# Ordering of PSUM bank pW between the attention output path and the next K/V projection in a hand-synchronised attention plus MoE pipeline

A Trainium2 kernel in raw Bass, reviewed for correctness before it was run.

## The reference

~~~python
import numpy as np
import jax
import jax.numpy as jnp
def _softmax(x, axis=-1):
    return jax.nn.softmax(x, axis=axis)
def _gelu(x):
    return jax.nn.gelu(x, approximate=True)
def _silu(x):
    return jax.nn.silu(x)
def _sigmoid(x):
    return jax.nn.sigmoid(x)
def _layernorm(x, axis=-1, eps=1e-05):
    m = jnp.mean(x, axis=axis, keepdims=True)
    v = jnp.var(x, axis=axis, keepdims=True)
    return (x - m) / jnp.sqrt(v + eps)
def _scatter_add(tgt, idx, src, axis=0):
    return tgt.at[idx].add(src)
def _segment_sum(src, seg, n):
    return jax.ops.segment_sum(src, seg, n)
kernel_name = 'mk_seq_postln_d1_jaxref_r8_2f11e6'
def setup_inputs(seed: int=0):
    np.random.seed(seed)
    _w = jnp.asarray
    def _L0_attn_setup():
        import jax, jax.numpy as jnp
        import numpy as np
        EMBED = 128
        WIN = 128
        NUM_HEADS = 16
        HQ = 16
        HKV = 4
        HEAD_DIM = EMBED // NUM_HEADS
        G = HQ // HKV
        key = jax.random.key(seed)
        k = jax.random.split(key, 5)
        B, S = (1, 256)
        x = jax.random.normal(k[0], (B, S, EMBED), dtype=jnp.float32)
        Wq = jax.random.normal(k[1], (HQ * HEAD_DIM, EMBED), dtype=jnp.float32) * 0.02
        Wk = jax.random.normal(k[2], (HKV * HEAD_DIM, EMBED), dtype=jnp.float32) * 0.02
        Wv = jax.random.normal(k[3], (HKV * HEAD_DIM, EMBED), dtype=jnp.float32) * 0.02
        Wo = jax.random.normal(k[4], (EMBED, HQ * HEAD_DIM), dtype=jnp.float32) * 0.02
        return {'x': x, 'Wq': Wq, 'Wk': Wk, 'Wv': Wv, 'Wo': Wo}
    _L0_attn_in = _L0_attn_setup()
    def _L0_ffn_setup():
        import jax, jax.numpy as jnp
        import numpy as np
        TOP_K = 2
        key = jax.random.key(seed)
        ks = jax.random.split(key, 5)
        B, T, D, E, F = (2, 256, 128, 8, 256)
        scale_d = 1.0 / np.sqrt(D)
        scale_f = 1.0 / np.sqrt(F)
        return {'x': jax.random.normal(ks[0], (B, T, D), jnp.float32), 'kernel_router_DE': jax.random.normal(ks[1], (D, E), jnp.float32) * scale_d, 'kernel_gating_EDF': jax.random.normal(ks[2], (E, D, F), jnp.float32) * scale_d, 'kernel_up_EDF': jax.random.normal(ks[3], (E, D, F), jnp.float32) * scale_d, 'kernel_down_EFD': jax.random.normal(ks[4], (E, F, D), jnp.float32) * scale_f}
    _L0_ffn_in = _L0_ffn_setup()
    _d = {'L0_attn_x': _L0_attn_in['x'], 'L0_attn_Wq': _L0_attn_in['Wq'], 'L0_attn_Wk': _L0_attn_in['Wk'], 'L0_attn_Wv': _L0_attn_in['Wv'], 'L0_attn_Wo': _L0_attn_in['Wo'], 'L0_ffn_kernel_router_DE': _L0_ffn_in['kernel_router_DE'], 'L0_ffn_kernel_gating_EDF': _L0_ffn_in['kernel_gating_EDF'], 'L0_ffn_kernel_up_EDF': _L0_ffn_in['kernel_up_EDF'], 'L0_ffn_kernel_down_EFD': _L0_ffn_in['kernel_down_EFD']}
    _x0 = _d['L0_attn_x']
    _d['L0_attn_x'] = jax.random.normal(jax.random.fold_in(jax.random.key(seed), 1), (2, 2048, 128), dtype=_x0.dtype)
    del _x0
    return _d
def reference(L0_attn_x, L0_attn_Wq, L0_attn_Wk, L0_attn_Wv, L0_attn_Wo, L0_ffn_kernel_router_DE, L0_ffn_kernel_gating_EDF, L0_ffn_kernel_up_EDF, L0_ffn_kernel_down_EFD):
    def _L0_attn_ref(x, Wq, Wk, Wv, Wo):
        import jax, jax.numpy as jnp
        import numpy as np
        EMBED = 128
        WIN = 128
        NUM_HEADS = 16
        HQ = 16
        HKV = 4
        HEAD_DIM = EMBED // NUM_HEADS
        G = HQ // HKV
        B, S, _ = x.shape
        W = 2 * WIN + 1
        scale = 1.0 / np.sqrt(HEAD_DIM).astype(np.float32)
        Q = (x @ Wq.T).reshape(B, S, HKV, G, HEAD_DIM)
        K = (x @ Wk.T).reshape(B, S, HKV, HEAD_DIM)
        V = (x @ Wv.T).reshape(B, S, HKV, HEAD_DIM)
        offs = jnp.arange(W) - WIN
        idx = jnp.arange(S)[:, None] + offs[None, :]
        valid = (idx >= 0) & (idx < S)
        idxc = jnp.clip(idx, 0, S - 1)
        K_win = K[:, idxc]
        V_win = V[:, idxc]
        scores = jnp.einsum('bskgd,bswkd->bskgw', Q, K_win) * scale
        scores = jnp.where(valid[None, :, None, None, :], scores, jnp.float32(-jnp.inf))
        attn = jax.nn.softmax(scores, axis=-1)
        out = jnp.einsum('bskgw,bswkd->bskgd', attn, V_win)
        out = out.reshape(B, S, HQ * HEAD_DIM)
        return out @ Wo.T
    def _L0_ffn_ref(x, kernel_router_DE, kernel_gating_EDF, kernel_up_EDF, kernel_down_EFD):
        import jax, jax.numpy as jnp
        import numpy as np
        TOP_K = 2
        E = kernel_router_DE.shape[-1]
        x = x.astype(jnp.float32)
        router_logits_BTE = jnp.einsum('BTD,DE->BTE', x, kernel_router_DE)
        probs_BTE = jax.nn.softmax(router_logits_BTE.astype(jnp.float32), axis=-1)
        weights_BTX, indices_BTX = jax.lax.top_k(probs_BTE, TOP_K)
        norm_weights_BTX = jax.nn.softmax(weights_BTX, axis=-1)
        one_hot_BTXE = jax.nn.one_hot(indices_BTX, num_classes=E, dtype=jnp.float32)
        full_weights_BTE = jnp.sum(one_hot_BTXE * norm_weights_BTX[..., None], axis=2)
        gating_BTEF = jnp.einsum('BTD,EDF->BTEF', x, kernel_gating_EDF)
        fuse_BTEF = jax.nn.silu(gating_BTEF) * jnp.einsum('BTD,EDF->BTEF', x, kernel_up_EDF)
        down_BTED = jnp.einsum('BTEF,EFD->BTED', fuse_BTEF, kernel_down_EFD)
        out_BTD = jnp.einsum('BTED,BTE->BTD', down_BTED, full_weights_BTE)
        return out_BTD.astype(jnp.float32)
    x = L0_attn_x
    x = _layernorm(x + _L0_attn_ref(x, L0_attn_Wq, L0_attn_Wk, L0_attn_Wv, L0_attn_Wo), axis=-1)
    x = _layernorm(x + _L0_ffn_ref(x, L0_ffn_kernel_router_DE, L0_ffn_kernel_gating_EDF, L0_ffn_kernel_up_EDF, L0_ffn_kernel_down_EFD), axis=-1)
    return x
_drawn_inputs = setup_inputs
def setup_inputs(seed=0):
    import zlib
    import numpy as np
    out = dict(_drawn_inputs(seed))
    spreads = {}
    factors = {'L0_attn_Wq': 8.0, 'L0_attn_Wk': 8.0, 'L0_attn_Wv': 2.886}
    for name, (base, spread) in spreads.items():
        noise = np.random.default_rng([zlib.crc32(name.encode()), seed]).standard_normal(out[name].shape)
        drawn = base * np.exp(spread * noise) if base else spread * noise
        out[name] = jnp.asarray(drawn.astype(out[name].dtype))
    for name, factor in factors.items():
        out[name] = (out[name] * factor).astype(out[name].dtype)
    return out
~~~

## The kernel before

This version failed with a data race:

~~~text
PsumBankConflict: PSUM bank conflict (core 0): PE WRITE(pW) and the earlier Activation READ(pW) both use PSUM bank 4, partitions 0-31, and nothing orders them: the earlier instruction is Activation instruction #42 and engine PE is only synchronized with Activation instructions through #41. Two engines may not access one 2048-byte PSUM bank within the same 32-partition quadrant at the same time, reads included and whether or not their bytes overlap (here partitions 0-127 on Activation and 0-95 on PE): the bank is one single-ported RAM per partition and the hardware does not arbitrate. On trn2 the NEFF runs to completion and NRT reports TRAINIUM_NC_ERROR_TYPE_PSUM_COLLISION (NRT_EXEC_COMPLETED_WITH_ERR, code 1004), a colliding read can return corrupted data and a colliding Activation or DVE write is mostly dropped; measured for every pairing of a PE write, an Activation read or write and a DVE read or write in one block, clean across quadrants and across banks. Order the two with a semaphore wait, or put them on different banks. (neuron-cc's scheduler fences such pairs, in a pass concourse does not run; Tile serializes the accesses to each PSUM bank.)
Prior Instruction I-3240 : ACT TensorCopy wait:S[attT_psum]>=1 out=[dt.float32@attT_set:[[128, 128], [1, 128]]] in=[dt.float32@pW_set+256:[[512, 128], [1, 128]]]  update:S[attT_done]++1
[cut]
~~~

~~~python
from contextlib import ExitStack
import numpy as np
import concourse.bass as bass
from concourse import mybir
F32 = mybir.dt.float32
F32R = mybir.dt.float32r
BF16 = mybir.dt.bfloat16
I32 = mybir.dt.int32
ALU = mybir.AluOpType
ACT = mybir.ActivationFunctionType
AX = mybir.AxisListType
P = 128
D = 128
SEQ = 2048
NB = 2
TOK = NB * SEQ
NT = TOK // P
TPS = SEQ // P
KV, G, HD = 4, 4, 8
C = 32
CH = P // C
VW = 64
QC = P
TC = CH * QC
NU = 9
E, F = 8, 256
FH = F // P
SCALE = 1.0 / float(np.sqrt(np.float32(HD)))
BIG = 1e30
EPS = 1e-5
NG = NT // 4
NH = E * FH
LN_OPS = 15
LN2_OPS = 23
RT_OPS = 23
RSQRT_SEED = 0x5F3759DF
C_ID, C_FLAG, C_REV, C_MASK = 0, P, P + NT, P + NT + E
C_END = C_MASK + 6 * P
ONE_Q, A_LEFT, A_RIGHT, ONE_K, B_LEFT, B_RIGHT, BLOCK = 0, 1, 2, 3, 4, 5, 6
A_UNITS = [(0, 0), (0, 1), (1, 0), (2, 0), (3, 0), (1, 1), (2, 1), (3, 1), None]
def attention_moe(nc, x, xT, wq, wk, wv, wo, wr, wg, wu, wd, consts, kx_rows, blocks, out, v_scr):
    with ExitStack() as ctx:
        def sb(name, shape, dt=F32):
            return ctx.enter_context(nc.sbuf_tensor(name, shape, dt))
        def pb(name):
            return ctx.enter_context(nc.psum_tensor(name, [P, 512], F32))
        def sem(name):
            return ctx.enter_context(nc.semaphore(name))
        cst = sb("cst", [P, C_END])
        blk = sb("blk", [P, KV])
        ident = cst[:, C_ID:C_ID + P]
        mask = sb("mask", [C, 6, P], BF16)
        wq_sb = sb("wq_sb", [P, G, P])
        wk_sb = sb("wk_sb", [P, 96])
        wv_sb = sb("wv_sb", [P, KV * HD])
        wo_sb = sb("wo_sb", [P, D])
        wr_sb = sb("wr_sb", [P, E])
        xt = sb("xt", [P, 4, P])
        z = sb("z", [P, NT, D])
        x1h = sb("x1h", [P, TOK], F32R)
        x1l = sb("x1l", [P, TOK], F32R)
        q = sb("q", [P, 4, TC], F32R)
        kt = sb("kt", [96, P], F32R)
        kx = sb("kx", [P, 4, CH, KV, C], F32R)
        vn = sb("vn", [P, 2, KV * HD])
        vx = sb("vx", [P, 4, CH, VW])
        vx_e = vx[:, :, :, 0:KV * (HD + 1)].rearrange("p s c (v e) -> p s c v e", v=KV)
        probs = sb("probs", [P, 2, NU, TC])
        mp = sb("mp", [P, 3, CH, KV])
        nm = sb("nm", [P, CH, KV])
        oT = sb("oT", [P, 2 * QC])
        rden = sb("rden", [P // 2, G, 2, KV])
        att = sb("att", [P // 2, 2, G, KV, HD])
        attT = sb("attT", [P, P])
        st6 = sb("st6", [P, 4, 6])
        mv = sb("mv", [P, 4, 2])
        nw = sb("nw", [P, 4, 4])
        x1s = sb("x1s", [P, 4, D])
        x1T = sb("x1T", [P, TC])
        rt = sb("rt", [P, 8, 4, E])
        rs = sb("rs", [P, 12, 4])
        wt = sb("wt", [P, NT, E])
        raw = sb("raw", [P, 2, 1024])
        gh = sb("gh", [P, E * F], F32R)
        gl = sb("gl", [P, E * F], F32R)
        uh = sb("uh", [P, E * F], F32R)
        ul = sb("ul", [P, E * F], F32R)
        wd_sb = sb("wd_sb", [P, NH, D])
        sg = probs[:, 0, 0:2, :]
        hid = probs[:, 0, 2:6, :]
        def rt_v(i):
            return rt[:, i]
        pA = [pb("pA0"), pb("pA1")]
        pB = [pb("pB0"), pb("pB1")]
        pW = pb("pW")
        pQ = pb("pQ")
        pM = pb("pM")
        pO = pb("pO")
        s_cst = sem("s_cst")
        s_x0 = sem("s_x0")
        s_z = sem("s_z")
        s_kxr = sem("s_kxr")
        s_zero = sem("s_zero")
        s_ones = sem("s_ones")
        s_const = sem("s_const")
        s_raw = [sem(f"s_raw{i}") for i in range(4)]
        s_wd = sem("s_wd")
        s_split = sem("s_split")
        xt_in = sem("xt_in")
        kv_psum = sem("kv_psum")
        q_psum = sem("q_psum")
        k_hi = sem("k_hi")
        k_lo = sem("k_lo")
        v_copied = sem("v_copied")
        q_hi = sem("q_hi")
        q_lo = sem("q_lo")
        k_spread = sem("k_spread")
        v_out = sem("v_out")
        v_in = sem("v_in")
        a_psum = sem("a_psum")
        a_max = sem("a_max")
        nm_done = sem("nm_done")
        m_psum = sem("m_psum")
        m_in_q = sem("m_in_q")
        b_psum = sem("b_psum")
        exp_done = sem("exp_done")
        pv_done = sem("pv_done")
        oT_done = sem("oT_done")
        o_psum = sem("o_psum")
        den_done = sem("den_done")
        att_done = sem("att_done")
        attT_psum = sem("attT_psum")
        attT_done = sem("attT_done")
        y_psum = sem("y_psum")
        z_done = sem("z_done")
        st_done = sem("st_done")
        mv_done = sem("mv_done")
        ln_ops = sem("ln_ops")
        x1_kept = sem("x1_kept")
        x1T_psum = sem("x1T_psum")
        x1T_done = sem("x1T_done")
        x1h_done = sem("x1h_done")
        x1l_done = sem("x1l_done")
        lg_psum = sem("lg_psum")
        rt_ops = sem("rt_ops")
        rt_exp = sem("rt_exp")
        g_psum = sem("g_psum")
        u_psum = sem("u_psum")
        sg_done = sem("sg_done")
        h_done = sem("h_done")
        d_psum = sem("d_psum")
        acc_done = sem("acc_done")
        ln2_ops = sem("ln2_ops")
        s_out = sem("s_out")
        def has(t):
            return not isinstance(t, int) or 0 <= t < NT
        def wait(eng, s, n):
            if not isinstance(n, int) or n > 0:
                eng.wait_ge(s, n)
        def upto(n):
            return min(n, NT) if isinstance(n, int) else n
        FIRST, LOOP0, LOOPS, LAST = -2, 6, 5, NT + 6
        def steps(eng, step):
            def group(s, c):
                n = (s - c) // 4
                return n if (s - c) % 4 == 0 and 0 <= n < NG else None
            for s in range(FIRST, LOOP0):
                step(s, s % 4, group(s, 7), group(s, 8), group(s, 9))
            with eng.Fori(1, 1 + LOOPS) as it:
                for c in range(2, 6):
                    step(it * 4 + c, c % 4, it - 1 if c == 3 else None, it - 1 if c == 4 else None,
                         it - 1 if c == 5 else None)
            for s in range(LOOP0 + 4 * LOOPS, LAST):
                step(s, s % 4, group(s, 7), group(s, 8), group(s, 9))
        block = ctx.enter_context(nc.Block())
        @block.sync
        def _(sp):
            sp.dma_start(xt[:].rearrange("p s t -> p (s t)"), xT[:, 0:4 * P]).then_inc(s_x0, 16)
            for dst, src in ((wk_sb, wk), (wv_sb, wv), (wq_sb, wq), (blk, blocks), (cst, consts), (wo_sb, wo),
                             (wr_sb, wr)):
                sp.dma_start(dst[:], src).then_inc(s_cst, 16)
            sp.dma_start(probs[96:P, 1, 0:4, :], kx_rows).then_inc(s_kxr, 16)
            sp.dma_start(z[:], x.rearrange("(t p) d -> p t d", p=P)).then_inc(s_z, 16)
            sp.dma_start(raw[:, 0, :], wg[:, 0:1024]).then_inc(s_raw[0], 16)
            sp.dma_start(raw[:, 1, :], wg[:, 1024:2048]).then_inc(s_raw[1], 16)
            sp.dma_start(wd_sb[:], wd).then_inc(s_wd, 16)
            sp.wait_ge(s_zero, 2)
            x_tiles = xT.rearrange("d (n t) -> d n t", t=P)
            def value(n):
                return n if isinstance(n, int) else sp.snap(sp.to_reg(n))
            def step(s, j, ln, tr, rt):
                x4, v, k = s + 5, s + 1, s + 2
                x_used, x_before, at_x = value(s + 2), value(16 * (x4 - 4)), value(x4)
                v_landed, vx_used, vx_before, v_ready = value(16 * v + 16), value(v - 2), value(64 * v), value(k + 1)
                at_v, at_k = value(v), value(k)
                if has(x4) and (not isinstance(x4, int) or x4 >= 4):
                    wait(sp, q_psum, x_used)
                    wait(sp, xt_in, x_before)
                    sp.dma_start(xt[:, (j + 1) % 4, :], x_tiles[:, bass.ds(at_x, 1), :].rearrange(
                        "d o t -> d (o t)")).then_inc(xt_in, 16)
                if has(v):
                    wait(sp, v_out, v_landed)
                    wait(sp, pv_done, vx_used)
                    wait(sp, v_in, vx_before)
                    for h in range(KV):
                        sp.dma_start(
                            vx_e[h * C:(h + 1) * C, (j + 1) % 4, :, h, 0:HD],
                            v_scr[bass.ds(at_v, 1)].rearrange("o (c k) e -> k (o c) e", k=C)[:, :, h * HD:(h + 1) * HD],
                        ).then_inc(v_in, 16)
                if has(k):
                    wait(sp, v_copied, v_ready)
                    sp.dma_start(v_scr[bass.ds(at_k, 1)].rearrange("o t e -> t (o e)"),
                                 vn[:, j % 2, :]).then_inc(v_out, 16)
                if isinstance(s, int) and s in (0, 1):
                    sp.wait_ge(s_split, 2 * s + 2)
                    sp.dma_start(raw[:, s, :], wu[:, s * 1024:(s + 1) * 1024]).then_inc(s_raw[2 + s], 16)
            steps(sp, step)
            with sp.Fori(0, NG) as b:
                sp.wait_ge(ln2_ops, b * LN2_OPS + LN2_OPS)
                sp.dma_start(out.rearrange("(t p) d -> p t d", p=P)[:, bass.ds(b * 4, 4), :],
                             z[:, bass.ds(b * 4, 4), :]).then_inc(s_out, 16)
            sp.wait_ge(s_out, 16 * NG)
        @block.gpsimd
        def _(pool):
            pool.memset(kx[:].bitcast(F32), 0.0).then_inc(s_zero, 1)
            pool.memset(vx[:], 0.0).then_inc(s_zero, 1)
            pool.wait_ge(s_zero, 2)
            for h in range(KV):
                pool.memset(vx_e[h * C:(h + 1) * C, :, :, h, HD], 1.0).then_inc(s_ones, 1)
            pool.wait_ge(s_cst, 16 * 7)
            def step(s, j, ln, tr, rt):
                k = s + 2
                if has(k):
                    shape = [96, CH, KV, C]
                    wait(pool, k_lo, k + 1)
                    wait(pool, b_psum, NU * (k - 2))
                    pool.tensor_tensor(
                        kx[0:96, (j + 2) % 4],
                        kt[:].bitcast(F32).rearrange("p (c o k) -> p c o k", c=CH, o=1).broadcast_to(shape),
                        blk[0:96, :].rearrange("p (a v b) -> p a v b", a=1, b=1).broadcast_to(shape),
                        ALU.mult).then_inc(k_spread, 1)
                if isinstance(s, int) and 0 <= s < 4:
                    hi, lo = ((gh, gl), (uh, ul))[s // 2]
                    cols = slice((s % 2) * 1024, (s % 2 + 1) * 1024)
                    pool.wait_ge(s_raw[s], 16)
                    pool.tensor_copy(hi[:, cols], raw[:, s % 2, :]).then_inc(s_split, 1)
                    pool.wait_ge(s_split, 2 * s + 1)
                    pool.tensor_tensor(lo[:, cols], raw[:, s % 2, :], hi[:, cols].bitcast(F32),
                                       ALU.subtract).then_inc(s_split, 1)
                if tr is not None:
                    wait(pool, ln_ops, tr * LN_OPS + LN_OPS)
                    pool.tensor_copy(z[:, bass.ds(tr * 4, 4), :], x1s[:]).then_inc(x1_kept, 1)
            steps(pool, step)
        @block.tensor
        def _(pe):
            kx_cols = kx[:].rearrange("p s c v k -> p (s c v k)")
            def scores_a(a, j, u):
                pa = pA[(j + 1 + u) % 2]
                qs = (j + 1) % 4
                if u == 0:
                    wait(pe, q_lo, a + 1)
                    wait(pe, k_spread, a + 1)
                if u == 1:
                    wait(pe, k_spread, upto(a + 2))
                wait(pe, a_max, NU * a + u - 1)
                def keys(qc, i, i1, at, start):
                    while i < i1:
                        slot = (qs - 1 + i // CH) % 4
                        run = CH - i % CH
                        if slot < 3:
                            run += CH
                        n = min(i1 - i, run)
                        c0 = slot * CH + i % CH
                        mm = pe.matmul(pa[:, at:at + n * QC], q[:, qs, qc * QC:(qc + 1) * QC],
                                       kx_cols[:, c0 * QC:(c0 + n) * QC],
                                       start=start, stop=True, skip_group_check=True)
                        start = False
                        at += n * QC
                        i += n
                    return mm
                if A_UNITS[u] is None:
                    for qc in range(CH):
                        keys(qc, qc + 8, qc + 9, qc * QC, qc == 0)
                    mm = pe.matmul(pa[:], mask[:, ONE_Q, :],
                                   mask[:, A_RIGHT:A_RIGHT + 1, :].broadcast_to([C, CH, P]),
                                   start=False, stop=True, skip_group_check=True)
                else:
                    qc, half = A_UNITS[u]
                    mm = keys(qc, qc + 4 * half, qc + 4 * half + 4, 0, True)
                    if half == 0:
                        mm = pe.matmul(pa[:, 0:QC], mask[:, ONE_Q, :], mask[:, A_LEFT, :],
                                       start=False, stop=True, skip_group_check=True)
                mm.then_inc(a_psum, 1)
            def scores_b(s, j, u):
                bank = pB[(j + u) % 2]
                if u == 0:
                    wait(pe, m_in_q, s + 1)
                wait(pe, exp_done, NU * s + u - 1)
                def keys(i, qa, qb):
                    return pe.matmul(bank[:, qa * QC:qb * QC],
                                     kx[:, (j - 1 + i // CH) % 4, i % CH].rearrange("p v k -> p (v k)"),
                                     q[:, j, qa * QC:qb * QC], start=(i == u), stop=True, skip_group_check=True)
                def edge(which, qc):
                    return pe.matmul(bank[:, qc * QC:(qc + 1) * QC], mask[:, ONE_K, :], mask[:, which, :],
                                     start=False, stop=True, skip_group_check=True)
                mm = keys(u, 0, min(u + 1, CH))
                if u + 1 < CH:
                    keys(u + NU, u + 1, CH)
                if u < CH:
                    mm = edge(B_LEFT, u)
                if u + 1 < CH:
                    mm = edge(B_RIGHT, u + 1)
                if u == NU - 1:
                    mm = edge(B_RIGHT, 0)
                mm.then_inc(b_psum, 1)
            PV = [[(0, 0, 1, 0), (0, 1, 2, NU)] + [(u, 0, 2, u) for u in range(1, NU)],
                  [(0, 2, 4, NU), (1, 2, 4, 1 + NU), (2, 2, 3, 2), (2, 3, 4, 2 + NU)]
                  + [(u, 2, 4, u) for u in range(3, NU)]]
            def values(p, j, first, last):
                for n in range(first, last):
                    if n == 0:
                        wait(pe, exp_done, NU * p + NU)
                        v_tiles = upto(p + 2)
                        wait(pe, v_in, v_tiles * 64)
                        wait(pe, oT_done, p)
                    for half in range(2):
                        u, qa, qb, i = PV[half][n]
                        mm = pe.matmul(pO[half * VW:(half + 1) * VW, (qa - 2 * half) * QC:(qb - 2 * half) * QC],
                                       vx[:, (j - 2 + i // CH) % 4, i % CH, :],
                                       probs[:, (j - 1) % 2, u, qa * QC:qb * QC],
                                       start=(n == 0), stop=(n == len(PV[0]) - 1), skip_group_check=True)
                if last == len(PV[0]):
                    mm.then_inc(pv_done, 1)
            share = [0, 0, 2, 3, 4, 5, 6, 7, 8, len(PV[0])]
            def step(s, j, ln, tr, rt):
                k = s + 2
                if s == FIRST if isinstance(s, int) else False:
                    pe.wait_ge(s_cst, 16 * 7)
                    pe.wait_ge(s_x0, 16)
                    pe.wait_ge(s_ones, KV)
                    pe.wait_ge(s_const, 2)
                if has(k):
                    xk = xt[:, (j + 2) % 4, :]
                    if not isinstance(k, int) or k >= 4:
                        wait(pe, xt_in, 16 * (k - 3))
                    wait(pe, v_copied, k)
                    wait(pe, z_done, s - 3)
                    pe.matmul(pW[0:96, 0:P], wk_sb[:], xk, start=True, stop=True, skip_group_check=True)
                    pe.matmul(pW[:, P:P + KV * HD], xk, wv_sb[:], start=True, stop=True,
                              skip_group_check=True).then_inc(kv_psum, 1)
                    wait(pe, q_lo, k)
                    if rt is not None:
                        wait(pe, x1T_done, rt + 1)
                    for g in range(G):
                        mm = pe.matmul(pQ[:, g * P:(g + 1) * P], wq_sb[:, g, :], xk, start=True, stop=True,
                                       skip_group_check=True)
                    mm.then_inc(q_psum, 1)
                if has(s):
                    wait(pe, nm_done, s + 1)
                    wait(pe, m_in_q, s)
                    wait(pe, att_done, s - 2)
                    if rt is not None:
                        wait(pe, rt_ops, rt * RT_OPS + 2)
                    for qc in range(CH):
                        mm = pe.transpose(pM[0:KV, qc * QC:(qc + 1) * QC], nm[:, qc, :], ident)
                    mm.then_inc(m_psum, 1)
                f, w = s - 3, s - 2
                for u in range(NU):
                    if has(w) and u == 2:
                        wait(pe, oT_done, w + 1)
                        wait(pe, m_in_q, upto(s + 1))
                        wait(pe, att_done, w)
                    if has(w) and u == 5:
                        wait(pe, att_done, w + 1)
                        wait(pe, z_done, w)
                        wait(pe, v_copied, upto(k + 1))
                    if has(s + 1):
                        scores_a(s + 1, j, u)
                    if has(s):
                        scores_b(s, j, u)
                    if has(s - 1) and share[u] < share[u + 1]:
                        values(s - 1, j, share[u], share[u + 1])
                    if has(f) and u == 1:
                        wait(pe, attT_done, f + 1)
                        wait(pe, v_copied, upto(k + 1))
                        pe.matmul(pW[:, 384:512], attT[:], wo_sb[:], start=True, stop=True,
                                  skip_group_check=True).then_inc(y_psum, 1)
                    if has(w) and u == 2:
                        for g in range(G):
                            mm = pe.transpose(pM[0:P // 2, g * P:(g + 1) * P], oT[:, g::G], ident)
                        mm.then_inc(o_psum, 1)
                    if has(w) and u == 5:
                        for half in range(2):
                            mm = pe.transpose(pW[:, 256 + half * 64:320 + half * 64],
                                              att[:, half].rearrange("p g v d -> p (g v d)"), ident[0:64, 0:64])
                        mm.then_inc(attT_psum, 1)
                    if tr is not None and u == 3:
                        wait(pe, ln_ops, tr * LN_OPS + LN_OPS)
                        wait(pe, q_lo, upto(s + 3))
                        for t in range(4):
                            mm = pe.transpose(pQ[:, t * P:(t + 1) * P], x1s[:, t, :], ident)
                        mm.then_inc(x1T_psum, 1)
                    if tr is not None and u == 6:
                        wait(pe, x1T_done, tr + 1)
                        wait(pe, m_in_q, upto(s + 1))
                        wait(pe, att_done, upto(s - 1))
                        for t in range(4):
                            mm = pe.matmul(pM[:, t * E:(t + 1) * E], x1T[:, t * P:(t + 1) * P], wr_sb[:],
                                           start=True, stop=True, skip_group_check=True)
                        mm.then_inc(lg_psum, 1)
            steps(pe, step)
            pe.wait_ge(s_split, 8)
            pe.wait_ge(s_wd, 16)
            pe.wait_ge(a_max, NU * NT)
            pe.wait_ge(exp_done, NU * NT)
            pe.wait_ge(z_done, NT)
            pe.wait_ge(x1T_done, NG)
            def gate_up(b, n):
                cols = slice(n * P, (n + 1) * P)
                xs = bass.ds(b * TC, TC)
                def product(bank, hi, lo):
                    pe.matmul(bank[:], hi[:, cols], x1h[:, xs], start=True, stop=False)
                    pe.matmul(bank[:], hi[:, cols], x1l[:, xs], start=False, stop=False)
                    return pe.matmul(bank[:], lo[:, cols], x1h[:, xs], start=False, stop=True)
                wait(pe, sg_done, b * NH + (n - 1))
                wait(pe, h_done, b * NH + (n - 1))
                product(pA[n % 2], gh, gl).then_inc(g_psum, 1)
                product(pB[n % 2], uh, ul).then_inc(u_psum, 1)
            def down(b, e):
                bank = (pW, pQ)[e % 2]
                wait(pe, h_done, b * NH + (FH * e + FH))
                wait(pe, acc_done, b * E + (e - 1))
                for t in range(4):
                    for f in range(FH):
                        n = FH * e + f
                        mm = pe.matmul(bank[:, t * P:(t + 1) * P], hid[:, n % 4, t * P:(t + 1) * P],
                                       wd_sb[:, n, :], start=(f == 0), stop=(f == FH - 1), skip_group_check=True)
                mm.then_inc(d_psum, 1)
            def experts(b, before):
                wait(pe, x1l_done, b + 1)
                for n in range(NH):
                    gate_up(b, n)
                    if n % 2 and n >= 3:
                        down(b, (n - 3) // 2)
                    if n == 1 and before is not None:
                        down(before, E - 1)
            experts(0, None)
            with pe.Fori(1, NG) as b:
                experts(b, b - 1)
            down(NG - 1, E - 1)
        @block.scalar
        def _(act):
            act.wait_ge(s_cst, 16 * 7)
            act.wait_ge(s_kxr, 16)
            act.wait_ge(s_zero, 2)
            act.copy(mask[:].rearrange("p a b -> p (a b)"), cst[0:C, C_MASK:C_END]).then_inc(s_const, 1)
            act.copy(kx[96:P].rearrange("p s c v k -> p (s c v k)"),
                     probs[96:P, 1, 0:4, :].rearrange("p a b -> p (a b)")).then_inc(s_const, 1)
            act.wait_ge(s_const, 2)
            def step(s, j, ln, tr, rt):
                k = s + 2
                if has(k):
                    wait(act, kv_psum, k + 1)
                    wait(act, k_spread, k)
                    act.activation(kt[:], pW[0:96, 0:P], ACT.Copy).then_inc(k_hi, 1)
                    wait(act, q_psum, k + 1)
                    wait(act, b_psum, NU * (k - 3))
                    act.activation(q[:, (j + 2) % 4, :].rearrange("p (t g) -> p g t", g=G),
                                   pQ[:].rearrange("p (g t) -> p g t", g=G), ACT.Identity,
                                   bias=cst[:, bass.ds(k + C_FLAG, 1)], scale=SCALE).then_inc(q_hi, 1)
                if has(s):
                    wait(act, m_psum, s + 1)
                    act.activation(q[96:96 + KV, j, :], pM[0:KV, :], ACT.Copy).then_inc(m_in_q, 1)
                w = s - 2
                if has(w):
                    wait(act, pv_done, w + 1)
                    wait(act, o_psum, w)
                    act.copy(oT[:], pO[:, 0:2 * QC]).then_inc(oT_done, 1)
                for u in range(NU):
                    if has(s):
                        wait(act, b_psum, NU * s + u + 1)
                        if u == 0:
                            wait(act, pv_done, s - 1)
                        act.activation(probs[:, j % 2, u, :], pB[(j + u) % 2][:], ACT.Exp).then_inc(exp_done, 1)
                    if has(w) and u == 6:
                        wait(act, attT_psum, w + 1)
                        wait(act, y_psum, w)
                        act.copy(attT[:], pW[:, 256:384]).then_inc(attT_done, 1)
                    if tr is not None and u == 3:
                        wait(act, x1T_psum, tr + 1)
                        wait(act, lg_psum, tr)
                        wait(act, x1l_done, tr)
                        act.copy(x1T[:], pQ[:]).then_inc(x1T_done, 1)
                        wait(act, x1T_done, tr + 1)
                        act.copy(x1h[:, bass.ds(tr * TC, TC)], x1T[:]).then_inc(x1h_done, 1)
                    if rt is not None and u == 0:
                        wait(act, rt_ops, rt * RT_OPS + 2)
                        act.activation(rt_v(1), rt_v(0), ACT.Exp).then_inc(rt_exp, 1)
                    if rt is not None and u == 6:
                        wait(act, rt_ops, rt * RT_OPS + 17)
                        act.activation(rs[:, 7, :], rs[:, 6, :], ACT.Exp).then_inc(rt_exp, 1)
            steps(act, step)
            act.wait_ge(pv_done, NT)
            with act.Fori(0, NG) as b:
                for n in range(NH):
                    act.wait_ge(g_psum, b * NH + (n + 1))
                    act.activation(sg[:, n % 2, :], pA[n % 2][:], ACT.Silu).then_inc(sg_done, 1)
        @block.vector
        def _(dve):
            def rsqrt_op(n, var, sem_inc):
                a, y, h = nw[:, 0, :], nw[:, 1, :], nw[:, 2, :]
                if n == 0:
                    op = dve.tensor_scalar(a, var, EPS, None, ALU.add)
                elif n == 1:
                    op = dve.tensor_scalar(y.bitcast(I32), a.bitcast(I32), -0.5, float(RSQRT_SEED),
                                           ALU.mult, ALU.add)
                elif n % 3 == 2:
                    op = dve.scalar_tensor_tensor(h, y, -0.5, y, ALU.mult, ALU.mult)
                elif n % 3 == 0:
                    op = dve.tensor_tensor(h, h, a, ALU.mult)
                else:
                    op = dve.scalar_tensor_tensor(y, h, 1.5, y, ALU.add, ALU.mult)
                op.then_inc(sem_inc, 1)
            def normalise(dst, t, i, sem_inc):
                dve.tensor_scalar(dst, tile(t), mv[:, i, 0:1], nw[:, 1, i:i + 1], ALU.subtract,
                                  ALU.mult).then_inc(sem_inc, 1)
            def tile(t):
                return z[:, bass.ds(t, 1), :].rearrange("p o d -> p (o d)")
            def ln_op(g, n):
                if n == 0:
                    wait(dve, mv_done, g * 4 + 4)
                wait(dve, ln_ops, g * LN_OPS + n)
                if n < 11:
                    rsqrt_op(n, mv[:, :, 1], ln_ops)
                else:
                    if n == 11:
                        wait(dve, x1_kept, g)
                        wait(dve, x1T_psum, g)
                    normalise(x1s[:, n - 11, :], g * 4 + (n - 11), n - 11, ln_ops)
            def each(v):
                return v.rearrange("p (t o) -> p t o", o=1).broadcast_to([P, 4, E])
            def rt_op(g, n):
                lg = pM[:, 0:4 * E].rearrange("p (t e) -> p t e", e=E)
                ls, ex, pr, eq, key, one1, one2, p2 = (rt_v(i) for i in range(8))
                mx, sm, ri, m1, km, m2, dm, e2, den, w1, w2 = (rs[:, i, :] for i in range(11))
                rev = cst[:, C_REV:C_REV + E].rearrange("p (o e) -> p o e", o=1).broadcast_to([P, 4, E])
                if n == 0:
                    wait(dve, lg_psum, g + 1)
                if n == 2:
                    wait(dve, rt_exp, g * 2 + 1)
                if n == 17:
                    wait(dve, rt_exp, g * 2 + 2)
                wait(dve, rt_ops, g * RT_OPS + n)
                def largest(dst, src):
                    return dve.tensor_reduce(dst, src, AX.X, ALU.max)
                if n == 0:
                    op = largest(mx, lg)
                elif n == 1:
                    op = dve.tensor_tensor(ls, lg, each(mx), ALU.subtract)
                elif n == 2:
                    op = dve.tensor_reduce(sm, ex, AX.X, ALU.add)
                elif n == 3:
                    op = dve.reciprocal(ri, sm)
                elif n == 4:
                    op = dve.tensor_tensor(pr, ex, each(ri), ALU.mult)
                elif n == 5:
                    op = largest(m1, pr)
                elif n == 6:
                    op = dve.tensor_tensor(eq, pr, each(m1), ALU.is_equal)
                elif n == 7:
                    op = dve.tensor_tensor(key, eq, rev, ALU.mult)
                elif n == 8:
                    op = largest(km, key)
                elif n == 9:
                    op = dve.tensor_tensor(one1, key, each(km), ALU.is_equal)
                elif n == 10:
                    op = dve.scalar_tensor_tensor(p2, one1, -2.0, pr, ALU.mult, ALU.add)
                elif n == 11:
                    op = largest(m2, p2)
                elif n == 12:
                    op = dve.tensor_tensor(eq, p2, each(m2), ALU.is_equal)
                elif n == 13:
                    op = dve.tensor_tensor(key, eq, rev, ALU.mult)
                elif n == 14:
                    op = largest(km, key)
                elif n == 15:
                    op = dve.tensor_tensor(one2, key, each(km), ALU.is_equal)
                elif n == 16:
                    op = dve.tensor_tensor(dm, m2, m1, ALU.subtract)
                elif n == 17:
                    op = dve.tensor_scalar(den, e2, 1.0, None, ALU.add)
                elif n == 18:
                    op = dve.reciprocal(w1, den)
                elif n == 19:
                    op = dve.tensor_tensor(w2, e2, w1, ALU.mult)
                elif n == 20:
                    op = dve.tensor_tensor(one1, one1, each(w1), ALU.mult)
                elif n == 21:
                    op = dve.tensor_tensor(one2, one2, each(w2), ALU.mult)
                else:
                    op = dve.tensor_tensor(wt[:, bass.ds(g * 4, 4), :], one1, one2, ALU.add)
                op.then_inc(rt_ops, 1)
            dve.wait_ge(s_z, 16)
            def step(s, j, ln, tr, rt):
                k = s + 2
                if has(k):
                    wait(dve, k_hi, k + 1)
                    dve.tensor_tensor(kt[64:96, :], pW[64:96, 0:P], kt[64:96, :].bitcast(F32),
                                      ALU.subtract).then_inc(k_lo, 1)
                    wait(dve, v_out, 16 * (k - 1))
                    dve.tensor_copy(vn[:, j % 2, :], pW[:, P:P + KV * HD]).then_inc(v_copied, 1)
                    wait(dve, q_hi, k + 1)
                    ql = q[32:64, (j + 2) % 4, :].rearrange("p (t g) -> p g t", g=G)
                    dve.scalar_tensor_tensor(ql, pQ[32:64, :].rearrange("p (g t) -> p g t", g=G), SCALE,
                                             ql.bitcast(F32), ALU.mult, ALU.subtract).then_inc(q_lo, 1)
                a = s + 1
                f, w = s - 3, s - 2
                for u in range(NU):
                    if has(f) and u == 4:
                        wait(dve, z_done, f + 1)
                    if has(f) and u == 5:
                        wait(dve, st_done, f + 1)
                    if has(a):
                        pa = pA[(j + 1 + u) % 2]
                        wait(dve, a_psum, NU * a + u + 1)
                        if u == 0:
                            wait(dve, nm_done, a)
                        if A_UNITS[u] is None:
                            dve.tensor_reduce(mp[:, 2], pa[:].rearrange("p (c v k) -> p c v k", c=CH, v=KV),
                                              AX.X, ALU.max).then_inc(a_max, 1)
                        else:
                            qc, half = A_UNITS[u]
                            dve.tensor_reduce(mp[:, half, qc], pa[:].rearrange("p (i v k) -> p v i k", v=KV, k=C),
                                              AX.XY, ALU.max).then_inc(a_max, 1)
                    if has(w) and u == 2:
                        o = pM[0:P // 2, :].rearrange("p (g h e) -> p g h e", g=G, h=2)
                        wait(dve, o_psum, w + 1)
                        wait(dve, att_done, w)
                        dve.reciprocal(rden[:], o[:, :, :, HD:KV * (HD + 1):HD + 1]).then_inc(den_done, 1)
                    if has(w) and u == 3:
                        o = pM[0:P // 2, :].rearrange("p (g h e) -> p g h e", g=G, h=2)[:, :, :, 0:KV * (HD + 1)]
                        wait(dve, den_done, w + 1)
                        wait(dve, attT_psum, w)
                        dve.tensor_tensor(
                            att[:].rearrange("p h g v d -> p g h v d"),
                            o.rearrange("p g h (v e) -> p g h v e", v=KV)[:, :, :, :, 0:HD],
                            rden[:].rearrange("p g h (v o) -> p g h v o", o=1).broadcast_to([P // 2, G, 2, KV, HD]),
                            ALU.mult).then_inc(att_done, 1)
                    if ln is not None and u < 8:
                        for n in range(2 * u, min(2 * u + 2, LN_OPS)):
                            ln_op(ln, n)
                    if rt is not None:
                        for n in range(2 + (7 * u + 2) // 3, 2 + (7 * (u + 1) + 2) // 3):
                            if n < RT_OPS:
                                rt_op(rt, n)
                    if tr is not None and u == 5:
                        wait(dve, x1h_done, tr + 1)
                        dve.tensor_tensor(x1l[:, bass.ds(tr * TC, TC)], x1T[:],
                                          x1h[:, bass.ds(tr * TC, TC)].bitcast(F32), ALU.subtract).then_inc(x1l_done, 1)
                    if tr is not None and u == 7:
                        rt_op(tr, 0)
                        rt_op(tr, 1)
                    if has(f) and u == 2:
                        wait(dve, y_psum, f + 1)
                        dve.tensor_tensor(tile(f), pW[:, 384:512], tile(f), ALU.add).then_inc(z_done, 1)
                    if has(f) and u == 4:
                        dve.bn_stats(st6[:, (j - 3) % 4, :], tile(f)).then_inc(st_done, 1)
                    if has(f) and u == 8:
                        dve.bn_aggr(mv[:, (j - 3) % 4, :], st6[:, (j - 3) % 4, :]).then_inc(mv_done, 1)
                if has(a):
                    wait(dve, a_max, NU * a + NU)
                    wait(dve, m_psum, a)
                    dve.tensor_reduce(nm[:], mp[:].rearrange("p n c v -> p c v n"), AX.X, ALU.max,
                                      negate=True).then_inc(nm_done, 1)
            steps(dve, step)
            dve.wait_ge(pv_done, NT)
            dve.wait_ge(x1_kept, NG)
            def hidden(b, n):
                dve.wait_ge(sg_done, b * NH + (n + 1))
                dve.wait_ge(u_psum, b * NH + (n + 1))
                wait(dve, d_psum, b * E + ((n - 4) // 2 + 1))
                dve.tensor_tensor(hid[:, n % 4, :], sg[:, n % 2, :], pB[n % 2][:], ALU.mult).then_inc(h_done, 1)
            def accumulate(b, e):
                bank = (pW, pQ)[e % 2]
                dve.wait_ge(d_psum, b * E + (e + 1))
                wait(dve, acc_done, b * E + e)
                for t in range(4):
                    op = dve.scalar_tensor_tensor(
                        tile(b * 4 + t), bank[:, t * P:(t + 1) * P],
                        wt[:, bass.ds(b * 4 + t, 1), e], tile(b * 4 + t), ALU.mult, ALU.add)
                op.then_inc(acc_done, 1)
            def ln2_op(b, n):
                if n >= 8:
                    wait(dve, ln2_ops, b * LN2_OPS + n)
                if n < 4:
                    dve.bn_stats(st6[:, n, :], tile(b * 4 + n)).then_inc(ln2_ops, 1)
                elif n < 8:
                    dve.bn_aggr(mv[:, n - 4, :], st6[:, n - 4, :]).then_inc(ln2_ops, 1)
                elif n < 19:
                    rsqrt_op(n - 8, mv[:, :, 1], ln2_ops)
                else:
                    normalise(tile(b * 4 + (n - 19)), b * 4 + (n - 19), n - 19, ln2_ops)
            def experts(b, before):
                for n in range(NH):
                    if before is not None and n == 3:
                        dve.wait_ge(acc_done, before * E + E)
                    if before is not None and n == 4:
                        dve.wait_ge(ln2_ops, before * LN2_OPS + 4)
                    hidden(b, n)
                    if n >= 4 and n % 2 == 0:
                        accumulate(b, (n - 4) // 2)
                    if before is not None and n in (0, 2):
                        accumulate(before, E - 2 + n // 2)
                    if before is not None and n >= 3:
                        first, last = ((0, 4), (4, 8))[n - 3] if n < 5 else (2 * n - 2, 2 * n)
                        for i in range(first, min(last, LN2_OPS)):
                            ln2_op(before, i)
            experts(0, None)
            with dve.Fori(1, NG) as b:
                experts(b, b - 1)
            accumulate(NG - 1, E - 2)
            accumulate(NG - 1, E - 1)
            for n in range(LN2_OPS):
                if n == 0:
                    dve.wait_ge(acc_done, NG * E)
                if n == 4:
                    dve.wait_ge(ln2_ops, (NG - 1) * LN2_OPS + 4)
                ln2_op(NG - 1, n)
def constants():
    cst = np.zeros((P, C_END), np.float32)
    cst[:, C_ID:C_ID + P] = np.eye(P)
    for slot in range(4):
        for t in range(NT):
            j = t % 4
            outside = (t % TPS == 0 and slot == (j - 1) % 4) or (t % TPS == TPS - 1 and slot == (j + 1) % 4)
            cst[100 + slot, C_FLAG + t] = -BIG if outside else 0.0
    cst[:, C_REV:C_REV + E] = np.arange(E, 0, -1)
    m = cst[0:C, C_MASK:C_END].reshape(C, 6, P)
    row = np.arange(C)[:, None]
    tok_g = np.arange(P)[None, :] // G
    v_tok = np.arange(P)[None, :] % C
    m[:, ONE_Q] = row == tok_g
    m[:, A_LEFT] = np.where(v_tok < row, -BIG, 0.0)
    m[:, A_RIGHT] = np.where(v_tok > row, -BIG, 0.0)
    m[:, ONE_K] = row == v_tok
    m[:, B_LEFT] = np.where(row < tok_g, -BIG, 0.0)
    m[:, B_RIGHT] = np.where(row > tok_g, -BIG, 0.0)
    kx_rows = np.zeros((C, 4, CH, KV, C), np.float32)
    for v in range(KV):
        kx_rows[v, :, :, v, :] = 1.0
    for slot in range(4):
        kx_rows[4 + slot, slot] = 1.0
    blocks = np.zeros((P, KV), np.float32)
    for r in range(96):
        blocks[r, (r % 32) // HD] = 1.0
    return cst, kx_rows.reshape(C, 4, TC), blocks
def kernel(L0_attn_x, L0_attn_Wq, L0_attn_Wk, L0_attn_Wv, L0_attn_Wo, L0_ffn_kernel_router_DE,
           L0_ffn_kernel_gating_EDF, L0_ffn_kernel_up_EDF, L0_ffn_kernel_down_EFD):
    from concourse import bacc
    from concourse.bass_utils import run_bass_kernel_spmd
    x = np.ascontiguousarray(L0_attn_x).reshape(TOK, D)
    w_q = np.asarray(L0_attn_Wq).reshape(KV, G, HD, D).transpose(3, 1, 0, 2).reshape(D, G, 1, KV * HD)
    wq = np.zeros((D, G, P), np.float32)
    wq[:, :, 0:96] = np.broadcast_to(w_q, (D, G, 3, KV * HD)).reshape(D, G, 96)
    w_k = np.asarray(L0_attn_Wk).T.reshape(D, 1, KV * HD)
    cst, kx_rows, blocks = constants()
    arrays = {
        "x": x,
        "xT": np.ascontiguousarray(x.T),
        "wq": wq,
        "wk": np.ascontiguousarray(np.broadcast_to(w_k, (D, 3, KV * HD)).reshape(D, 96)),
        "wv": np.ascontiguousarray(np.asarray(L0_attn_Wv).T),
        "wo": np.ascontiguousarray(np.asarray(L0_attn_Wo).reshape(D, KV, G, HD).transpose(2, 1, 3, 0).reshape(P, D)),
        "wr": np.ascontiguousarray(L0_ffn_kernel_router_DE),
        "wg": np.ascontiguousarray(np.asarray(L0_ffn_kernel_gating_EDF).transpose(1, 0, 2).reshape(D, E * F)),
        "wu": np.ascontiguousarray(np.asarray(L0_ffn_kernel_up_EDF).transpose(1, 0, 2).reshape(D, E * F)),
        "wd": np.ascontiguousarray(
            np.asarray(L0_ffn_kernel_down_EFD).reshape(E * FH, P, D).transpose(1, 0, 2)),
        "consts": cst,
        "kx_rows": kx_rows,
        "blocks": blocks,
    }
    nc = bacc.Bacc("TRN2", target_bir_lowering=False, num_devices=1)
    ins = [nc.dram_tensor(n, a.shape, mybir.dt.from_np(a.dtype), kind="ExternalInput").ap() for n, a in arrays.items()]
    out = nc.dram_tensor("out", (TOK, D), F32, kind="ExternalOutput").ap()
    v_scr = nc.dram_tensor("v_scr", (NT, P, KV * HD), F32, kind="Internal").ap()
    attention_moe(nc, *ins, out, v_scr)
    r = run_bass_kernel_spmd(nc, [arrays], core_ids=[0])
    return r.results[0]["out"].reshape(NB, SEQ, D)
~~~

## The change

The kernel pipelines windowed attention over 32 token tiles across all engines, then runs the expert layer, with every semaphore written by hand. Bank `pW` is shared by the K and V projections, the transposed attention output and the output projection. The change makes the tensor engine wait for the scalar engine's copy of the previous tile's transposed attention out of `pW` before it writes the next K projection there. This should give every pair of accesses to that bank an order.

~~~diff
--- before.py
+++ after.py
@@ -344,8 +344,9 @@
                     if not isinstance(k, int) or k >= 4:
                         wait(pe, xt_in, 16 * (k - 3))
                     wait(pe, v_copied, k)
                     wait(pe, z_done, s - 3)
+                    wait(pe, attT_done, s - 2)
                     pe.matmul(pW[0:96, 0:P], wk_sb[:], xk, start=True, stop=True, skip_group_check=True)
                     pe.matmul(pW[:, P:P + KV * HD], xk, wv_sb[:], start=True, stop=True,
                               skip_group_check=True).then_inc(kv_psum, 1)
                     wait(pe, q_lo, k)
~~~

## The check

The check is the build for the chip, then a run in the instruction-level simulator with its race detector on. The run must end, and the outputs must be finite and agree with the reference within bounds. The ways it can end:

A. it passes
B. a data race: two accesses to the same memory (SBUF, PSUM or DRAM) that nothing orders, a PSUM bank conflict among them
C. a semaphore race: a wait that different increments can meet, or an increment or clear that is not ordered with a wait and can change what the wait sees
D. deadlock or hang: instructions wait on each other for ever, whether the build finds the cycle, the simulator stops, or the run times out
E. NaN or inf turns up in an output or on the way
F. wrong values: finite, but they differ from the reference by more than the check allows
G. a read of memory that was never written or still holds another tile's data, or an access out of bounds
H. the build refuses the kernel: no space, an operand or instruction that the hardware rules do not allow, or a check of the builder such as low-precision accumulation
I. the chip stops the program with an error

## The review, before the run

**The new wait.** At step s the last attT copy was issued in ACT step s-1 for tile s-3, so `attT_done` reaches s-2. `wait(pe, attT_done, s - 2)` is therefore the exact count. It causes no cycle: that copy needs `attT_psum` from PE step s-1, u==5, and `y_psum` from u==1, both issued earlier. At s=2 the value is 0 and the wait is skipped. Inside the Fori it is an ordinary expression, like `att_done, s - 2`.

**pW, other pairs.**
- K/V readers: `v_copied` implies `k_hi` and `k_lo` through DVE. Safe.
- attT transposes at u==5 wait `z_done, w` and `v_copied`. The older attT copy is covered by the `attT_done, f + 1` wait before the y matmul. Safe.
- The y reader is covered by `z_done, s - 3` in the next step. Safe.

**pA, pB, pO.** The alternating banks are covered by `a_max` and `exp_done` at u-1, also across the tile change. pO waits `oT_done, p`. Safe.

**pQ.** Q waits `q_lo, k`, and `x1T_done` when `rt` is set. The x1s transposes wait for this step's `q_lo`. Safe.

**SBUF and DMA.** `probs`, `vn`, `vx`, `xt`, `att` and `x1T` each have a reuse wait with the right count. DMA semaphores have one transfer in flight or are waited for in full. The MoE phase waits for the drained attention banks.

**Deadlock.** Following the u-level interleave of PE, ACT, DVE and Pool over a full group (ln, tr and rt steps) shows no cycle. For example, ACT at u==6 of an rt step needs 17 `rt_ops`; DVE reaches op 16 at u==6 before it waits for `rt_exp`.

**pM is the least trusted place.** Three things share it: the nm transposes, the o transposes and the router logits. The logits are written in a tr step at u==6 and read by `rt_op(tr, 0)` and `rt_op(tr, 1)` at u==7. The next write must follow those reads. PE's only wait for them is `wait(pe, rt_ops, rt * RT_OPS + 2)`, and it sits inside `if has(s):`.

In the steady state the rt step has a valid s, so this works. In the drain it does not:
- `group(s, 8)` gives tr=6 at s=32. PE writes the logits there, and DVE reads `pM[:, 0:32]` at u==7.
- At s=33, rt=6, but `has(33)` is false because NT=32. The `rt_ops` wait is skipped.
- w=31 is still valid, so at u==2 PE writes `pM[0:P // 2, ...]` over all 512 columns.

The waits before that write do not help:
- `oT_done` 32 comes from ACT at the head of step 33, before ACT's own `rt_ops` wait at u==0.
- `m_in_q` is capped at 32 and was met in step 31.
- `att_done` 31 is DVE's att(30), at step 32, u==3, before the logit reads at u==7.
- The y matmul at u==1 waits `attT_done` 31, an ACT copy in step 32, and ACT had then seen DVE only through `x1l_done` 6.

No path leads from `rt_op(6, 1)` to the o transposes of tile 31. They share the bank, quadrants 0 and 1, and even the bytes in columns 0–31. The Trainium skill's PSUM page says accesses to one bank and quadrant from two engines must be ordered, since the hardware does not arbitrate. A detector that follows semaphore order will report PE WRITE(pM) against DVE READ(pM), whatever the timing.

For tr=7 no o transposes follow, and its logit matmul waits `att_done` 32, which lies after `rt_op(6, 1)`. Step 33 is the one hole found.

The previous run stopped near step 3, so the drain had not been exercised. The build already succeeded, and one more wait should not alter that.

Chances: A 4%, B 90%, C 1%, D 2%, E 0.5%, F 1%, G 0.5%, H 0.5%, I 0.5%.

Forecast: B

## The result

The version failed with a data race.

~~~text
PsumBankConflict: PSUM bank conflict (core 0): PE WRITE(pM) and the earlier DVE READ(pM) both use PSUM bank 6, partitions 0-31, and nothing orders them: the earlier instruction is DVE instruction #819 and engine PE is only synchronized with DVE instructions through #815. Two engines may not access one 2048-byte PSUM bank within the same 32-partition quadrant at the same time, reads included and whether or not their bytes overlap (here partitions 0-127 on DVE and 0-63 on PE): the bank is one single-ported RAM per partition and the hardware does not arbitrate. On trn2 the NEFF runs to completion and NRT reports TRAINIUM_NC_ERROR_TYPE_PSUM_COLLISION (NRT_EXEC_COMPLETED_WITH_ERR, code 1004), a colliding read can return corrupted data and a colliding Activation or DVE write is mostly dropped; measured for every pairing of a PE write, an Activation read or write and a DVE read or write in one block, clean across quadrants and across banks. Order the two with a semaphore wait, or put them on different banks. (neuron-cc's scheduler fences such pairs, in a pass concourse does not run; Tile serializes the accesses to each PSUM bank.)
Prior Instruction I-5040 : DVE TensorTensor wait:S[rt_ops]>=139 out=[dt.float32@rt_set:[[256, 128], [1, 32]]] in=[dt.float32@pM_set:[[512, 128], [1, 32]], dt.float32@rs_set:[[48, 128], [1, 4], [0, 8]]] op=AluOpType.subtract  update:S[rt_ops]++1
Current Instruction I-2642 :  PE Matmult wait:S[att_done]>=31 out=[dt.float32@pM_set:[[512, 64], [1, 128]]] in=[dt.float32@cst_set:[[936, 128], [1, 128]], dt.float32@oT_set:[[256, 128], [4, 64]]] start_tensor_calc=True stop_tensor_calc=True is_transpose=True tile_size=(128, 64) tile_position=(0, 0) 
~~~

## The repair

A later version passed the same check. Against the failing version:

~~~diff
--- before.py
+++ after.py
@@ -371,6 +371,8 @@
                         wait(pe, oT_done, w + 1)
                         wait(pe, m_in_q, upto(s + 1))
                         wait(pe, att_done, w)
+                        if rt is not None:
+                            wait(pe, rt_ops, rt * RT_OPS + 2)
                     if has(w) and u == 5:
                         wait(pe, att_done, w + 1)
                         wait(pe, z_done, w)
~~~

## Why

**What shares the bank.** Bank `pM` has three PE writers: the `nm` transposes, the `oT` transposes and the router logits. The logits of group `tr` are written at u==6. DVE reads them at u==7 of the same step through `rt_op(tr, 0)` and `rt_op(tr, 1)`, each over `pM[:, 0:4 * E]`, on all 128 partitions. PE may write `pM` again only after those two reads.

**The wait that should order it.** In the failing version PE has one such wait, `wait(pe, rt_ops, rt * RT_OPS + 2)`. It stands in the block guarded by `if has(s):`, before the `nm` transposes. While the step still has a tile s, the later `oT` transposes of that step are covered too, because PE runs in program order. The guard of the `oT` transposes is `has(w)` with w = s-2, so they continue for two steps after `has(s)` has become false.

**The trip.** NT is 32.
- At s=32, `group(s, 8)` gives 24 // 4 = 6, so tr is 6. PE writes the logits of group 6 and DVE runs `rt_op(6, 0)` and `rt_op(6, 1)` at u==7.
- At s=33, `group(s, 9)` gives rt = 6, but `has(33)` is false and the `rt_ops` wait is not emitted.
- w is 31, so at u==2 PE waits `oT_done` 32, `m_in_q` 32 and `att_done` 31, then writes `pM[0:P // 2, ...]`.

**The match with the message.** The prior instruction waits `rt_ops` >= 139. That is 6 * 23 + 1, hence `rt_op(6, 1)`, the subtract that reads `pM` and `mx`. The current instruction waits `att_done` >= 31, reads `oT` with step 4 over 64 columns and writes 64 partitions by 128 columns. That is the g = 0 transpose of tile 31.

`att_done` reaches 31 with the `att` multiply of tile 30, at step 32, u==3. After it DVE issues `bn_stats`, the `x1l` subtract, `rt_op(6, 0)` and `rt_op(6, 1)`. If only data operations are numbered, a sync point at #815 and a read at #819 are exactly these four apart. How the tool numbers instructions is not stated, so this is agreement rather than proof.

The other waits carry no newer knowledge of DVE. `oT_done` 32 comes from ACT before its own `rt_ops` wait in that step. `m_in_q` 32 had already been waited for in step 31, before `scores_b` of tile 31. The y matmul's `attT_done` 31 comes from an ACT copy in step 32, before ACT has waited on anything after DVE's logit reads.

**The repair.** Under `if has(w) and u == 2:` it adds `wait(pe, rt_ops, rt * RT_OPS + 2)`, guarded by `rt is not None`. At s=33 this is 140, the count after `rt_op(6, 1)`. The write then follows the read on every path, so this cures the race. It cannot block: everything DVE waits for up to `rt_op(6, 1)` comes from instructions of step 32 or earlier, and PE reaches this wait in step 33.

In the rt steps up to s=29 the earlier wait under `has(s)` has already been met, so the new one changes nothing there. At s=37, rt is 7 and w is 35, so neither the wait nor a write exists. At s=36 the logits of group 7 wait `att_done` 32, set in step 33 after `rt_op(6, 1)`.

**The change under review.** `wait(pe, attT_done, s - 2)` concerns `pW`. The earlier `pW` conflict is no longer reported, and this line has no part in the `pM` conflict. The earlier run stopped at the `pW` conflict, so it showed nothing about `pM` in the drain. The repaired version passed with both waits.

The evidence does not show how far apart the read and the write lie in time.

## On a chip

It can do harm: the Trainium skill's PSUM page says a TensorE write that meets a VectorE read in one bank and quadrant raises `PSUM_COLLISION` and mostly gives the reader wrong data, here the logits of group 6. By the code, a write that got wholly ahead of the read would also replace the logits in columns 0–31 of partitions 0–63. Whether the two would overlap or swap on a chip depends on timing that nothing here shows.

## The review in hindsight

The review named the fault that the run reported: the bank, the read, the write and the step. The deciding step was to ask not only whether a wait for the logit reads exists but under which guard: "it sits inside `if has(s):`". It then evaluated the guards at s=33, where `has(33)` is false while w=31 is still valid.

It also closed the indirect paths one by one, `oT_done`, `m_in_q`, `att_done` and `attT_done`. That ruled out an order by transitivity. Its "only through `x1l_done` 6" leaves out that ACT also knew of att(30) by way of PE's `attT_psum` 31, but that is no newer than `att_done` 31. Its "att(30), at step 32, u==3" is the operation that the message's `att_done` >= 31 refers to. "Step 33 is the one hole found" is borne out by the repair, which adds one wait at that place and passes.

Its finding that the new `attT_done` count is exact also holds by the code, and the run got past the `pW` conflict.

## What to carry to other kernels

In a software pipeline whose stages have their own validity guards, a wait protects a later stage's write only while the guard around the wait is true. Evaluate every guard in the fill and drain steps, and check that each write to a shared PSUM bank still has its wait when the earlier stages have ended. After a bank conflict is repaired, list all writers and readers of every other shared bank as well, since a run that stopped early says nothing about the steps it did not reach.
